# Output projection Wo moved from fp32 matmuls to a three-term float32r hi/lo split, with staging, splitting and phase-two ordering reworked

A Trainium2 kernel in raw Bass, reviewed for correctness before it was run.

## The reference

~~~python
import numpy as np
import jax
import jax.numpy as jnp
def _softmax(x, axis=-1):
    return jax.nn.softmax(x, axis=axis)
def _gelu(x):
    return jax.nn.gelu(x, approximate=True)
def _silu(x):
    return jax.nn.silu(x)
def _sigmoid(x):
    return jax.nn.sigmoid(x)
def _layernorm(x, axis=-1, eps=1e-05):
    m = jnp.mean(x, axis=axis, keepdims=True)
    v = jnp.var(x, axis=axis, keepdims=True)
    return (x - m) / jnp.sqrt(v + eps)
def _scatter_add(tgt, idx, src, axis=0):
    return tgt.at[idx].add(src)
def _segment_sum(src, seg, n):
    return jax.ops.segment_sum(src, seg, n)
kernel_name = 'mk_cond_resid_d4_seqx_r4_c012d0'
def setup_inputs(seed: int=0):
    np.random.seed(seed)
    _w = jnp.asarray
    def _rec_inputs():
        import jax
        import jax.numpy as jnp
        _rk = jax.random.key(seed)
        x = -0.000125 + 0.9999 * jax.random.normal(jax.random.fold_in(_rk, 1), (64, 64, 512), jnp.float32)
        _lenS = 64 - jax.random.randint(jax.random.fold_in(_rk, 7), (64,), 0, max(1, 64 // 4) + 1, jnp.int32)
        _lenS2 = 64 - jax.random.randint(jax.random.fold_in(_rk, 8), (64,), 0, max(1, 64 // 4) + 1, jnp.int32)
        itok_B_0_15 = jax.random.randint(jax.random.fold_in(_rk, 11), (64,), 0, 16, jnp.int32)
        itok_B_0_6 = jax.random.randint(jax.random.fold_in(_rk, 12), (64,), 0, 7, jnp.int32)
        itok_Bx257_0_4111 = jax.random.randint(jax.random.fold_in(_rk, 13), (64, 257), 0, 1028, jnp.int32)
        itok_B_37_3939 = jax.random.randint(jax.random.fold_in(_rk, 14), (64,), 37, 985, jnp.int32)
        itok_B_0_7 = jax.random.randint(jax.random.fold_in(_rk, 15), (64,), 0, 8, jnp.int32)
        fside_8xS_0 = -0.00162727 + 0.0609077 * jax.random.normal(jax.random.fold_in(_rk, 16), (8, 64), jnp.float32)
        return (x, itok_B_0_15, itok_B_0_6, itok_Bx257_0_4111, itok_B_37_3939, itok_B_0_7, fside_8xS_0)
    x, itok_B_0_15, itok_B_0_6, itok_Bx257_0_4111, itok_B_37_3939, itok_B_0_7, fside_8xS_0 = _rec_inputs()
    def _L0_cond_setup():
        import jax, jax.numpy as jnp
        import numpy as np
        key = jax.random.key(seed)
        k1, k2, k3, k4 = jax.random.split(key, 4)
        B, S, IN, OUT, E = (64, 64, 512, 512, 16)
        bound = 1.0 / np.sqrt(IN)
        x = jax.random.normal(k1, (B, S, IN), dtype=jnp.float32)
        idx = jax.random.randint(k2, (B,), 0, E, dtype=jnp.int64)
        W = jax.random.uniform(k3, (E, IN, OUT), dtype=jnp.float32, minval=-bound, maxval=bound)
        b = jnp.full((E, OUT), 0.1, dtype=jnp.float32)
        return {'x': x, 'id': idx, 'W': W, 'b': b}
    _L0_cond_all = _L0_cond_setup()
    _L0_cond_in = {k: v for k, v in _L0_cond_all.items() if k in ('W', 'b')}
    del _L0_cond_all
    def _L1_cond_setup():
        import jax, jax.numpy as jnp
        import numpy as np
        B, T, D_IN, D_OUT = (16, 512, 512, 512)
        N_ADAPTERS, RANK = (8, 16)
        key = jax.random.key(seed)
        k_x, k_w, k_a, k_b, k_s, k_idx = jax.random.split(key, 6)
        x = jax.random.normal(k_x, (B, T, D_IN), dtype=jnp.float32)
        W = jax.random.normal(k_w, (D_OUT, D_IN), dtype=jnp.float32) * (1.0 / np.sqrt(D_IN))
        A = jax.random.normal(k_a, (N_ADAPTERS, RANK, D_IN), dtype=jnp.float32) * 0.02
        Bm = jax.random.normal(k_b, (N_ADAPTERS, D_OUT, RANK), dtype=jnp.float32) * 0.02
        scalings = jnp.ones((N_ADAPTERS,), dtype=jnp.float32)
        adapter_idx = jax.random.randint(k_idx, (B,), 0, N_ADAPTERS, dtype=jnp.int32)
        return {'x': x, 'W': W, 'A': A, 'Bm': Bm, 'scalings': scalings, 'adapter_idx': adapter_idx}
    _L1_cond_all = _L1_cond_setup()
    _L1_cond_in = {k: v for k, v in _L1_cond_all.items() if k in ('W', 'A', 'Bm', 'scalings')}
    del _L1_cond_all
    def _L2_cond_setup():
        import jax, jax.numpy as jnp
        import numpy as np
        H, G, HD = (8, 4, 64)
        GSZ = H // G
        BLOCK = 16
        WINDOW = 256
        SCALE = 256.0 ** (-0.5)
        EPS = 1e-06
        THETA = 10000.0
        B, T, D = (16, 4, 512)
        NBLK = 257
        def _rms(x, scale):
            var = jnp.mean(x * x, axis=-1, keepdims=True)
            return x * jax.lax.rsqrt(var + EPS) * (1.0 + scale)
        def _rope(x, pos):
            half = HD // 2
            inv = 1.0 / THETA ** (jnp.arange(half, dtype=jnp.float32) / half)
            ang = pos[:, :, None].astype(jnp.float32) * inv
            cos = jnp.cos(ang)[:, None, :, :]
            sin = jnp.sin(ang)[:, None, :, :]
            x1, x2 = (x[..., :half], x[..., half:])
            return jnp.concatenate([x1 * cos - x2 * sin, x2 * cos + x1 * sin], axis=-1)
        key = jax.random.key(seed)
        ks = jax.random.split(key, 10)
        inv_d = 1.0 / np.sqrt(D)
        return {'x': jax.random.normal(ks[0], (B, T, D), jnp.float32), 'Wq': jax.random.normal(ks[1], (H * HD, D), jnp.float32) * inv_d, 'Wk': jax.random.normal(ks[2], (G * HD, D), jnp.float32) * inv_d, 'Wv': jax.random.normal(ks[3], (G * HD, D), jnp.float32) * inv_d, 'Wo': jax.random.normal(ks[4], (D, H * HD), jnp.float32) * inv_d, 'q_norm_scale': jax.random.normal(ks[5], (HD,), jnp.float32) * 0.02, 'k_norm_scale': jax.random.normal(ks[6], (HD,), jnp.float32) * 0.02, 'k_blocks': jax.random.normal(ks[7], (B * NBLK, G, BLOCK, HD), jnp.float32), 'v_blocks': jax.random.normal(ks[8], (B * NBLK, G, BLOCK, HD), jnp.float32), 'block_tables': jnp.arange(B * NBLK, dtype=jnp.int32).reshape(B, NBLK), 'kv_lens': jax.random.randint(ks[9], (B,), 0, 1024, dtype=jnp.int32)}
    _L2_cond_all = _L2_cond_setup()
    _L2_cond_in = {k: v for k, v in _L2_cond_all.items() if k in ('Wq', 'Wk', 'Wv', 'Wo', 'q_norm_scale', 'k_norm_scale', 'k_blocks', 'v_blocks')}
    del _L2_cond_all
    def _L3_cond_setup():
        import jax, jax.numpy as jnp
        import numpy as np
        B, C, T = (64, 64, 512)
        D, N = (64, 8)
        key = jax.random.key(seed)
        k_x, k_s, k_w, k_b = jax.random.split(key, 4)
        scale = 1.0 / np.sqrt(C)
        x = jax.random.normal(k_x, (B, C, T), dtype=jnp.float32)
        subjects = jax.random.randint(k_s, (B,), 0, N, dtype=jnp.int64)
        weights = jax.random.normal(k_w, (N, C, D), dtype=jnp.float32) * scale
        bias = jax.random.normal(k_b, (N, D), dtype=jnp.float32) * scale
        return {'x': x, 'subjects': subjects, 'weights': weights, 'bias': bias}
    _L3_cond_all = _L3_cond_setup()
    _L3_cond_in = {k: v for k, v in _L3_cond_all.items() if k in ('weights',)}
    del _L3_cond_all
    return {'x': x, 'itok_B_0_15': itok_B_0_15, 'itok_B_0_6': itok_B_0_6, 'itok_Bx257_0_4111': itok_Bx257_0_4111, 'itok_B_37_3939': itok_B_37_3939, 'itok_B_0_7': itok_B_0_7, 'fside_8xS_0': fside_8xS_0, 'L0_cond_W': _L0_cond_in['W'], 'L0_cond_b': _L0_cond_in['b'], 'L1_cond_W': _L1_cond_in['W'], 'L1_cond_A': _L1_cond_in['A'], 'L1_cond_Bm': _L1_cond_in['Bm'], 'L1_cond_scalings': _L1_cond_in['scalings'], 'L2_cond_Wq': _L2_cond_in['Wq'], 'L2_cond_Wk': _L2_cond_in['Wk'], 'L2_cond_Wv': _L2_cond_in['Wv'], 'L2_cond_Wo': _L2_cond_in['Wo'], 'L2_cond_q_norm_scale': _L2_cond_in['q_norm_scale'], 'L2_cond_k_norm_scale': _L2_cond_in['k_norm_scale'], 'L2_cond_k_blocks': _L2_cond_in['k_blocks'], 'L2_cond_v_blocks': _L2_cond_in['v_blocks'], 'L3_cond_weights': _L3_cond_in['weights']}
def reference(x, itok_B_0_15, itok_B_0_6, itok_Bx257_0_4111, itok_B_37_3939, itok_B_0_7, fside_8xS_0, L0_cond_W, L0_cond_b, L1_cond_W, L1_cond_A, L1_cond_Bm, L1_cond_scalings, L2_cond_Wq, L2_cond_Wk, L2_cond_Wv, L2_cond_Wo, L2_cond_q_norm_scale, L2_cond_k_norm_scale, L2_cond_k_blocks, L2_cond_v_blocks, L3_cond_weights):
    import jax
    import jax.numpy as jnp
    def _L0_cond_ref(x, id, W, b):
        import jax, jax.numpy as jnp
        import numpy as np
        Wg = W[id]
        bg = b[id]
        out = jnp.einsum('bsi,bio->bso', x, Wg) + bg[:, None, :]
        return out
    def _L1_cond_ref(x, W, A, Bm, scalings, adapter_idx):
        import jax, jax.numpy as jnp
        import numpy as np
        B, T, D_IN, D_OUT = (16, 512, 512, 512)
        N_ADAPTERS, RANK = (8, 16)
        H = jnp.einsum('btd,od->bto', x, W)
        A_b = A[adapter_idx]
        B_b = Bm[adapter_idx]
        s_b = scalings[adapter_idx]
        xa = jnp.einsum('btd,brd->btr', x, A_b)
        delta = jnp.einsum('btr,bor->bto', xa, B_b)
        delta = jax.lax.stop_gradient(delta * s_b[:, None, None])
        return H + delta
    def _L2_cond_ref(x, Wq, Wk, Wv, Wo, q_norm_scale, k_norm_scale, k_blocks, v_blocks, block_tables, kv_lens):
        import jax, jax.numpy as jnp
        import numpy as np
        H, G, HD = (8, 4, 64)
        GSZ = H // G
        BLOCK = 16
        WINDOW = 256
        SCALE = 256.0 ** (-0.5)
        EPS = 1e-06
        THETA = 10000.0
        B, T, D = (16, 4, 512)
        NBLK = 257
        def _rms(x, scale):
            var = jnp.mean(x * x, axis=-1, keepdims=True)
            return x * jax.lax.rsqrt(var + EPS) * (1.0 + scale)
        def _rope(x, pos):
            half = HD // 2
            inv = 1.0 / THETA ** (jnp.arange(half, dtype=jnp.float32) / half)
            ang = pos[:, :, None].astype(jnp.float32) * inv
            cos = jnp.cos(ang)[:, None, :, :]
            sin = jnp.sin(ang)[:, None, :, :]
            x1, x2 = (x[..., :half], x[..., half:])
            return jnp.concatenate([x1 * cos - x2 * sin, x2 * cos + x1 * sin], axis=-1)
        Bx, Tx, _ = x.shape
        q = jnp.einsum('btd,od->bto', x, Wq).reshape(Bx, Tx, H, HD).transpose(0, 2, 1, 3)
        k = jnp.einsum('btd,od->bto', x, Wk).reshape(Bx, Tx, G, HD).transpose(0, 2, 1, 3)
        v = jnp.einsum('btd,od->bto', x, Wv).reshape(Bx, Tx, G, HD).transpose(0, 2, 1, 3)
        q = _rms(q, q_norm_scale)
        k = _rms(k, k_norm_scale)
        pos = kv_lens[:, None] + jnp.arange(Tx, dtype=jnp.int32)
        q = _rope(q, pos)
        k = _rope(k, pos)
        slot = pos // BLOCK
        off = pos % BLOCK
        blk = jnp.take_along_axis(block_tables, slot, axis=1)
        k_blocks = k_blocks.at[blk, :, off, :].set(k.transpose(0, 2, 1, 3))
        v_blocks = v_blocks.at[blk, :, off, :].set(v.transpose(0, 2, 1, 3))
        k_all = k_blocks[block_tables].transpose(0, 2, 1, 3, 4).reshape(Bx, G, -1, HD)
        v_all = v_blocks[block_tables].transpose(0, 2, 1, 3, 4).reshape(Bx, G, -1, HD)
        S = k_all.shape[2]
        qg = q.reshape(Bx, G, GSZ, Tx, HD)
        scores = jnp.einsum('bghtd,bgsd->bghts', qg, k_all) * SCALE
        kpos = jnp.arange(S, dtype=jnp.int32)
        allowed = (kpos[None, None, :] <= pos[:, :, None]) & (kpos[None, None, :] > pos[:, :, None] - WINDOW)
        scores = jnp.where(allowed[:, None, None, :, :], scores, -jnp.inf)
        p = jax.nn.softmax(scores, axis=-1)
        o = jnp.einsum('bghts,bgsd->bghtd', p, v_all).reshape(Bx, H, Tx, HD)
        o = o.transpose(0, 2, 1, 3).reshape(Bx, Tx, H * HD)
        return jnp.einsum('bto,do->btd', o, Wo)
    def _L3_cond_ref(x, subjects, weights, bias):
        import jax, jax.numpy as jnp
        import numpy as np
        B, C, T = (64, 64, 512)
        D, N = (64, 8)
        w = weights[subjects]
        b = bias[subjects]
        out = jnp.einsum('bct,bcd->bdt', x, w)
        out = out + b[:, :, None]
        return out
    x = x + _L0_cond_ref(x, itok_B_0_15, L0_cond_W, L0_cond_b)
    x = x + _L1_cond_ref(x, L1_cond_W, L1_cond_A, L1_cond_Bm, L1_cond_scalings, itok_B_0_6)
    x = x + _L2_cond_ref(x, L2_cond_Wq, L2_cond_Wk, L2_cond_Wv, L2_cond_Wo, L2_cond_q_norm_scale, L2_cond_k_norm_scale, L2_cond_k_blocks, L2_cond_v_blocks, itok_Bx257_0_4111, itok_B_37_3939)
    x = x + _L3_cond_ref(x, itok_B_0_7, L3_cond_weights, fside_8xS_0)
    return x
_drawn_inputs = setup_inputs
def setup_inputs(seed=0):
    import zlib
    import numpy as np
    out = dict(_drawn_inputs(seed))
    spreads = {'L0_cond_b': (0.10000000149011612, 0.6), 'L1_cond_scalings': (1.0, 0.6)}
    factors = {'L2_cond_q_norm_scale': 8.0,
     'L2_cond_k_norm_scale': 64.0,
     'L2_cond_k_blocks': 3.181,
     'L2_cond_Wk': 4.945}
    for name, (base, spread) in spreads.items():
        noise = np.random.default_rng([zlib.crc32(name.encode()), seed]).standard_normal(out[name].shape)
        drawn = base * np.exp(spread * noise) if base else spread * noise
        out[name] = jnp.asarray(drawn.astype(out[name].dtype))
    for name, factor in factors.items():
        out[name] = (out[name] * factor).astype(out[name].dtype)
    return out
~~~

## The kernel before

This version passed the check below.

Parts that the change does not touch are left out, as marked.

~~~python
import concourse.bass as bass
from concourse import mybir
from contextlib import ExitStack
F32 = mybir.dt.float32
F32R = mybir.dt.float32r
I32 = mybir.dt.int32
ALU = mybir.AluOpType
ACT = mybir.ActivationFunctionType
AX = mybir.AxisListType
NB, T, D = 64, 64, 512
P = 128
DC = D // P
NP = NB // 2
NE, NA, RANK, NS = 16, 8, 16, 8
H, G, HD = 8, 4, 64
GP = G // 2
BLK, NSLOT, NBLK = 16, 257, 4112
WIN = 256
NK = WIN + T
KVD = 2 * G * HD
WSLOT = (WIN + T) // BLK + 1
NWIN = 254
RUNS = T // BLK + 1
NRUN = NB * RUNS
PREP_STEP = NP - 8
EPS = 1e-6
NONE = 60000
BIG = float(2.0 ** 100)
NEGLEN = WIN + WSLOT * BLK
BITS = 9
ROWLEN = NK + 2 ** BITS
def build(nc, a):
    ctx = ExitStack()
    with ctx:
        def sb(name, shape, dt=F32, scope=ctx):
            return scope.enter_context(nc.sbuf_tensor(name, shape, dt))
        def sem(name):
            return ctx.enter_context(nc.semaphore(name))
        new_rows = nc.dram_tensor("new_rows", (NB * T, KVD), F32).ap()
        x2_dram = nc.dram_tensor("x2_dram", (NP, P, D), F32).ap()
        q_dram = nc.dram_tensor("q_dram", (NB, P, GP * P), F32).ap()
        writer = nc.dram_tensor("writer", (NBLK, BLK), I32).ap()
        tok_dram = nc.dram_tensor("tok_dram", (NB, RUNS * BLK), F32).ap()
        blk_dram = nc.dram_tensor("blk_dram", (NB, RUNS), F32).ap()
# ... lines 45 to 89 left out
        ss = sb("ss", [P, 2, 12])
        rms = sb("rms", [P, 2, 12])
        tab = sb("tab", [P, 2, 2, 4, 32])
        rot_a = sb("rot_a", [P, 12, HD])
        rot_b = sb("rot_b", [P, 12, HD])
        rot = sb("rot", [P, 12, HD])
        q_rot = sb("q_rot", [P, 2, D])
        kv_out = sb("kv_out", [P, 2, KVD])
        q_t = sb("q_t", [P, 2, 2, DC, T])
        stage = sb("stage", [P, DC * (2 * D + KVD)])
        w1_stage = stage[:, 0:DC * D].rearrange("p (c n) -> p c n", c=DC)
        wqkv_stage = stage[:, DC * D:].rearrange("p (c n) -> p c n", c=DC)
        tok_row = stage[:, 0:NRUN * BLK].rearrange("p (r o) -> p r o", o=BLK)
        with ExitStack() as first:
            w1_hi, w1_lo = (sb(n, [P, DC, D], F32R, first) for n in ("w1_hi", "w1_lo"))
            wqkv_hi, wqkv_lo = (sb(n, [P, DC, D + KVD], F32R, first) for n in ("wqkv_hi", "wqkv_lo"))
            lora_a = sb("lora_a", [P, DC, P], F32, first)
            lora_b = sb("lora_b", [P, D], F32, first)
            x1t = sb("x1t", [P, DC, P], F32, first)
            x1t_hi, x1t_lo, x2t_hi, x2t_lo = (sb(n, [P, DC, P], F32R, first) for n in ("x1t_hi", "x1t_lo", "x2t_hi", "x2t_lo"))
        qpad = sb("qpad", [P, 4, G, P])
        wo = sb("wo", [P, DC, D])
        kt = sb("kt", [P, 2, GP, NK])
        big = sb("big", [P, 2 * 2 * G * NK])
        sm = big[:, 0:2 * G * NK].rearrange("p (s g n) -> p s g n", s=2, g=G)
        prob = big[:, 2 * G * NK:].rearrange("p (s g n) -> p s g n", s=2, g=G)
        mask = sb("mask", [P, 2, NK])
        neg_max = sb("neg_max", [P, 2, G])
        row_sum = sb("row_sum", [P, 2, G])
        recip = sb("recip", [P, 2, G])
        pt = sb("pt", [P, 2, 2, 2, P])
        pt2 = sb("pt2", [T, 2, 2, P])
        ot = sb("ot", [P, 2, DC, P])
        x2_in, x3, x4 = x_in, bias_in, x1
        bd = sb("bd", [P, 2, P])
        sbias = sb("sbias", [P, 2, 1])
        idx_now = sb("idx_now", [P, 4, 5], I32)
        kv = ring[:, :, 0:3 * KVD].rearrange("p s (c n) -> p s c n", c=3)
        ps = [ctx.enter_context(nc.psum_tensor(f"ps{i}", [P, 512], F32)) for i in range(8)]
        ps_l0, ps_t2, ps_t3, ps_t1, ps_q, ps_kv, ps_la, ps_l1 = ps
        ps_s, ps_kt, ps_pt, ps_pt2, ps_o, ps_x = ps[0:2], ps[2], ps[3:5], ps[5], ps[6], ps[7]
        ld_ids, ld_small, ld_w1, ld_wqkv, ld_late, ld_wo = (sem(n) for n in (
            "ld_ids", "ld_small", "ld_w1", "ld_wqkv", "ld_late", "ld_wo"))
        cols_i, win_idx_ready, win_loaded = sem("cols_i"), sem("win_idx_ready"), sem("win_loaded")
        dv = sem("dv")
        pool_set, gains_ready = sem("pool_set"), sem("gains_ready")
        runs_stored, runs_loaded, none_stored = sem("runs_stored"), sem("runs_loaded"), sem("none_stored")
        merged_ready, writer_stored, table_loaded = sem("merged_ready"), sem("writer_stored"), sem("table_loaded")
        rows_ready, idx_t, idx_ready = sem("rows_ready"), sem("idx_t"), sem("idx_ready")
        ld_in = [sem(f"ld_in{i}") for i in range(2)]
        ld_w0 = [sem(f"ld_w0{i}") for i in range(4)]
        l0_done, t1_done, la_done, h_done = sem("l0_done"), sem("t1_done"), sem("la_done"), sem("h_done")
        t2_done, qkv_done, t3_done = sem("t2_done"), sem("qkv_done"), sem("t3_done")
        x1_ready, xam_ready, x2_ready = sem("x1_ready"), sem("xam_ready"), sem("x2_ready")
        ss_ready, ab_ready = sem("ss_ready"), sem("ab_ready")
        w_hi_ready, w1_lo_ready, wqkv_lo_ready = sem("w_hi_ready"), sem("w1_lo_ready"), sem("wqkv_lo_ready")
        x1hi_ready, x1lo_ready, x2hi_ready, x2lo_ready = (sem(n) for n in ("x1hi_ready", "x1lo_ready", "x2hi_ready", "x2lo_ready"))
        x1t_ready, qt_ready, sqv_ready = sem("x1t_ready"), sem("qt_ready"), sem("sqv_ready")
        xb_ready, tab_ready, rms_a, rms_ready = sem("xb_ready"), sem("tab_ready"), sem("rms_a"), sem("rms_ready")
        rot_sum, rot_ready = sem("rot_sum"), sem("rot_ready")
        st_x2 = [sem(f"st_x2{i}") for i in range(2)]
        st_kv = [sem(f"st_kv{i}") for i in range(2)]
        st_q = [sem(f"st_q{i}") for i in range(2)]
        ld_q = [sem(f"ld_q{i}") for i in range(4)]
        ld_pair = [sem(f"ld_pair{i}") for i in range(2)]
        idx_copied = sem("idx_copied")
        g_old = [sem(f"g_old{i}") for i in range(4)]
        g_new = [sem(f"g_new{i}") for i in range(4)]
        s_done, kt_done, pt_done, pv_done = sem("s_done"), sem("kt_done"), sem("pt_done"), sem("pv_done")
        wo_done, l3_done = sem("wo_done"), sem("l3_done")
        mask_ready, sm_ready, recip_ready = sem("mask_ready"), sem("sm_ready"), sem("recip_ready")
        pt_ready, pt2_ready, ot_ready = sem("pt_ready"), sem("pt2_ready"), sem("ot_ready")
        x3_ready, x4_ready = sem("x3_ready"), sem("x4_ready")
        e_ready, kt_ready, prob_ready = sem("e_ready"), sem("kt_ready"), sem("prob_ready")
        st_out = [sem(f"st_out{i}") for i in range(2)]
        SMALL_DMAS = 10
        IN_DMAS = 6
        PAIR_DMAS = 5
        def loop(eng, step, slots, first, end, last):
            for n in range(first):
                step(n, n // slots, n % slots)
            with eng.Fori(first // slots, last // slots) as j:
                for s in range(slots):
                    step(j * slots + s, j, s)
            for n in range(last, end):
                step(n, n // slots, n % slots)
        def on(n, lag, count):
            return not isinstance(n, int) or 0 <= n - lag < count
        def wait(eng, semaphore, value):
            if not isinstance(value, int) or value > 0:
                eng.wait_ge(semaphore, value)
        waits_passed = {"pool": sem("pool_waits_passed"), "dve": sem("dve_waits_passed")}
        def wait_alone(eng, name, semaphore, value):
            wait(eng, semaphore, value)
            if not isinstance(value, int):
                eng.sem_inc(waits_passed[name], 1)
        block = ctx.enter_context(nc.Block())
        @block.sync
        def _(sp):
# ... lines 189 to 216 left out
            sp.dma_start(lora_a[:, :, :], a["la"]).then_inc(ld_w1, 16)
            sp.dma_start(w1_stage, a["w1"]).then_inc(ld_w1, 16)
            sp.dma_start(lora_b[:, :], a["lb"]).then_inc(ld_w1, 16)
            load_in(1, 0, 1)
# ... lines 221 to 240 left out
            sp.wait_ge(cols_i, 1)
            sp.dma_start(tok_dram, tok1[0:NB, :]).then_inc(runs_stored, 16)
            sp.dma_start(blk_dram, win_f[0:NB, 1, 0:RUNS]).then_inc(runs_stored, 16)
            sp.wait_ge(runs_stored, 32)
            sp.wait_ge(w1_lo_ready, 1)
            sp.wait_ge(wqkv_lo_ready, 1)
            sp.dma_start(tok_row.rearrange("p r o -> p (r o)"), tok_dram.rearrange("b n -> (b n)").partition_broadcast(P)).then_inc(
                runs_loaded, 16)
            sp.dma_start(blk_row[:, :], blk_dram.rearrange("b n -> (b n)").partition_broadcast(P)).then_inc(runs_loaded, 16)
            with sp.Fori(2, NP // 2) as j:
                for s in range(2):
                    phase_one(j * 2 + s, j, s)
            for k in range(NP, NP + 4):
                phase_one(k, k // 2, k % 2)
            sp.wait_ge(h_done, NP)
            sp.dma_start(wo[:, :, :], a["wo"]).then_inc(ld_wo, 16)
            for s in range(2):
                sp.wait_ge(st_q[s], NP // 2 * 16)
                sp.wait_ge(st_x2[s], NP // 2 * 16)
            sp.wait_ge(pool_set, 3)
            def load_queries(b, s):
                wait(sp, s_done, b * G - 3 * G if not isinstance(b, int) or b >= 4 else 0)
                src = q_dram[bass.ds(b, 1)].rearrange("o p (g m) -> (o p) g m", g=GP)
                for q in range(2):
                    dst = qpad[HD * q:HD * q + HD, s, :, :].rearrange("p (g q) m -> p g q m", q=2)[:, :, q, :]
                    sp.dma_start(dst, src[HD * q:HD * q + HD]).then_inc(ld_q[s], 16)
            for b in range(2):
                load_queries(b, b)
            def phase_two(b, j, s):
                if on(b, -2, NB):
                    load_queries(b + 2, (s + 2) % 4)
                if s % 2 == 0 and on(b, 6, NB):
                    k, t = (b // 2 if isinstance(b, int) else j * 2 + s // 2) - 3, 1 - s // 2
                    sp.wait_ge(x4_ready, k + 1)
                    sp.dma_start(a["out"][bass.ds(k, 1)].rearrange("o p d -> (o p) d"), x4[:, t, :]).then_inc(st_out[t], 16)
                if s % 2 == 0 and on(b, 2, NB):
                    k, t = (b // 2 if isinstance(b, int) else j * 2 + s // 2) - 1, 1 - s // 2
                    wait(sp, x4_ready, k - 1)
                    sp.dma_start(x2_in[:, t, :], x2_dram[bass.ds(k, 1)].rearrange("o p d -> (o p) d")).then_inc(ld_pair[t], 16)
# ... lines 280 to 292 left out
        def _(pool):
# ... lines 294 to 299 left out
            def store_writers():
                pool.wait_ge(none_stored, 16)
                pool.wait_ge(merged_ready, 1)
                for m in range(3):
                    n = P if m < 2 else NB
# ... lines 305 to 316 left out
            def split_wqkv():
                pool.wait_ge(w_hi_ready, 2)
                nc.gpsimd.tensor_tensor(wqkv_lo[:, :, :], wqkv_stage, wqkv_hi[:, :, :].bitcast(F32), ALU.subtract).then_inc(wqkv_lo_ready, 1)
            SIDE = {0: split_wqkv, PREP_STEP + 3: store_writers}
            for n in range(3):
# ... lines 322 to 350 left out
            pool.wait_ge(l0_done, NP)
            pool.wait_ge(h_done, NP)
            pool.wait_ge(qkv_done, NP)
            nc.gpsimd.memset(bd[:, :, :], 0.0)
            nc.gpsimd.memset(qpad[:, :, :, :], 0.0).then_inc(pool_set, 1)
            def gather_old(b, j, s):
                wait_alone(pool, "pool", pv_done, 2 * b - 6 if not isinstance(b, int) or b >= 4 else 0)
                nc.gpsimd.tensor_copy(idx_now[:, s, :], idx[:, bass.ds(b, 1), :].rearrange("p o n -> p (o n)")).then_inc(idx_copied, 1)
                wait_alone(pool, "pool", idx_copied, b + 1)
# ... lines 360 to 385 left out
        def _(pe):
            def phase_one(k, j, s):
                r = 1 - s
                if on(k, 0, NP):
# ... lines 390 to 393 left out
                    for c in range(DC):
                        for h in range(2):
                            last = nc.tensor.matmul(ps_l0[T * h:T * h + T, :], xt[:, s, c, T * h:T * h + T],
                                                    ring[:, 2 * s + h, c * D:(c + 1) * D], start=(c == 0), stop=(c == DC - 1))
                    last.then_inc(l0_done, 1)
                if on(k, 1, NP):
                    pe.wait_ge(x2_ready, k)
                    wait(pe, x2lo_ready, k - 1)
                    for c in range(DC):
                        last = nc.tensor.transpose(ps_t2[:, c * P:(c + 1) * P], x2[:, r, c * P:(c + 1) * P], ident[:, :])
                    last.then_inc(t2_done, 1)
                if isinstance(k, int) and k == NP:
                    pe.wait_ge(rows_ready, 1)
                    pe.wait_ge(x1hi_ready, NP)
                    for c in range(3):
                        n = P if c < 2 else T
                        last = nc.tensor.transpose(ps_t1[0:n, c * P:(c + 1) * P], rows[1][:, c * P:c * P + n], ident[:, :])
                    last.then_inc(idx_t, 1)
                if on(k, 2, NP):
                    pe.wait_ge(rot_ready, k - 1)
                    wait(pe, qt_ready, k - 2)
                    for c in range(DC):
                        last = nc.tensor.transpose(ps_t3[:, c * P:(c + 1) * P], q_rot[:, s, c * P:(c + 1) * P], ident[:, :])
                    last.then_inc(t3_done, 1)
                if on(k, 0, NP):
                    pe.wait_ge(x1_ready, k + 1)
# ... lines 420 to 422 left out
                    for c in range(DC):
                        last = nc.tensor.transpose(ps_t1[:, c * P:(c + 1) * P], x1[:, s, c * P:(c + 1) * P], ident[:, :])
                    last.then_inc(t1_done, 1)
                if on(k, 1, NP):
                    pe.wait_ge(x2hi_ready, k)
# ... lines 428 to 437 left out
                    for ps_out, n0 in ((ps_q, 0), (ps_kv, D)):
                        for c in range(DC):
                            nc.tensor.matmul(ps_out[:, :], x2t_lo[:, c, :], wqkv_hi[:, c, n0:n0 + D], start=False, stop=False)
                        for c in range(DC):
                            last = nc.tensor.matmul(ps_out[:, :], x2t_hi[:, c, :], wqkv_lo[:, c, n0:n0 + D], start=False, stop=(c == DC - 1))
                    last.then_inc(qkv_done, 1)
                if on(k, 0, NP):
                    pe.wait_ge(x1t_ready, k + 1)
                    wait(pe, xam_ready, k)
                    for c in range(DC):
                        last = nc.tensor.matmul(ps_la[:, 0:P], lora_a[:, c, :], x1t[:, c, :], start=(c == 0), stop=(c == DC - 1))
                    last.then_inc(la_done, 1)
                    wait(pe, x2_ready, k)
                    if isinstance(k, int) and k == 0:
# ... lines 452 to 459 left out
                    pe.wait_ge(xam_ready, k + 1)
                    nc.tensor.matmul(ps_l1[:, :], xam[:, s, :], lora_b[:, :], start=False, stop=True).then_inc(h_done, 1)
            loop(pe, phase_one, 2, 4, NP + 2, NP)
            pe.wait_ge(idx_ready, 1)
# ... lines 464 to 468 left out
            def transpose_keys(b, j, s, p):
# ... lines 470 to 473 left out
                for c in range(3):
                    n = P if c < 2 else T
                    last = nc.tensor.transpose(ps_kt[:, c * P:c * P + n], kv[0:n, s, c, p * P:(p + 1) * P], ident[0:n, 0:n])
                last.then_inc(kt_done, 1)
            for p in range(GP):
                transpose_keys(0, 0, 0, p)
            def phase_two(b, j, s):
                r = (s - 1) % 4
                first_half, second_half = s % 2 == 1 and on(b, 3, NB), s % 2 == 0 and on(b, 4, NB)
                pair = (b // 2 if isinstance(b, int) else j * 2 + s // 2) - (1 if s % 2 else 2)
                pair_s = (s // 2 + s % 2) % 2
                def scores(g):
                    wait(pe, sm_ready, G * b + g - 1)
                    if g % 2 == 0:
                        pe.wait_ge(kt_ready, 2 * b + g // 2 + 1)
                    if g == 0:
                        pe.wait_ge(ld_q[s], 32 * (j + 1))
                    nc.tensor.matmul(ps_s[g % 2][:, 0:NK], qpad[:, s, g, :], kt[:, s % 2, g // 2, :],
                                     start=True, stop=True).then_inc(s_done, 1)
                def transpose_probs(p):
# ... lines 494 to 496 left out
                    for q in range(2):
                        for c in range(3):
                            n = P if c < 2 else T
                            dst = ps_pt[p][:, (q * 2 + c) * P:(q * 2 + c + 1) * P] if c < 2 else \
                                ps_pt2[0:T, (p * 2 + q) * P:(p * 2 + q + 1) * P]
                            last = nc.tensor.transpose(dst, prob[:, r % 2, 2 * p + q, c * P:c * P + n], ident[:, :])
                    last.then_inc(pt_done, 1)
                def values(p):
                    pe.wait_ge(pt_ready, 2 * b - 1 + p)
                    pe.wait_ge(pt2_ready, 2 * b - 1 + p)
                    if p == 0:
                        wait(pe, ot_ready, b - 1)
                    for c in range(3):
                        n = P if c < 2 else T
                        for q in range(2):
                            rhs = pt[:, p, q, c, :] if c < 2 else pt2[:, p, q, :]
                            v0 = G * HD + (2 * p + q) * HD
                            last = nc.tensor.matmul(ps_o[HD * q:HD * q + HD, p * P:(p + 1) * P], kv[0:n, r, c, v0:v0 + HD], rhs,
                                                    start=(c == 0), stop=(c == 2))
                    last.then_inc(pv_done, 1)
                def project(chunks):
                    for c in chunks:
                        last = nc.tensor.matmul(ps_x[:, :], ot[:, pair_s, c, :], wo[:, c, :], start=(c == 0), stop=(c == DC - 1))
                    return last
                if on(b, 0, NB):
                    scores(0)
                    scores(1)
                if on(b, 1, NB):
                    transpose_probs(0)
                if on(b, 0, NB):
                    scores(2)
                    scores(3)
                if on(b, -1, NB):
                    transpose_keys(b + 1, j + (s == 3), (s + 1) % 4, 0)
                if on(b, 1, NB):
                    transpose_probs(1)
                if first_half:
                    pe.wait_ge(ot_ready, 2 * pair + 2)
                    if isinstance(b, int) and b == 3:
                        pe.wait_ge(ld_wo, 16)
                    wait(pe, x4_ready, pair)
                    project(range(DC // 2))
                if second_half:
                    project(range(DC // 2, DC)).then_inc(wo_done, 1)
                if on(b, 1, NB):
                    values(0)
                if on(b, -1, NB):
                    transpose_keys(b + 1, j + (s == 3), (s + 1) % 4, 1)
                if second_half:
                    pe.wait_ge(x3_ready, pair + 1)
                    pe.wait_ge(ld_pair[pair_s], PAIR_DMAS * 16 * j)
                    nc.tensor.matmul(ps_x[:, :], bd[:, pair_s, :], x3[:, pair_s, :], start=True, stop=True).then_inc(l3_done, 1)
                if on(b, 1, NB):
                    values(1)
            loop(pe, phase_two, 4, 4, NB + 3, NB - 4)
        @block.scalar
        def _(act):
            act.wait_ge(ld_w1, 4 * 16)
            nc.scalar.activation(w1_hi[:, :, :], w1_stage, ACT.Copy).then_inc(w_hi_ready, 1)
            def phase_one(k, j, s):
                r = 1 - s
                if on(k, 1, NP):
                    act.wait_ge(t2_done, k)
                    wait(act, qkv_done, k - 1)
                    nc.scalar.activation(x2t_hi[:, :, :].rearrange("p c t -> p (c t)"), ps_t2[:, :], ACT.Copy).then_inc(x2hi_ready, 1)
                if on(k, 2, NP):
                    act.wait_ge(t3_done, k - 1)
                    wait(act, st_q[s], 16 * j - 16)
                    nc.scalar.activation(q_t[:, s, :, :, :], ps_t3[:, :].rearrange("p (c h t) -> p h c t", c=DC, h=2),
                                         ACT.Copy).then_inc(qt_ready, 1)
                if on(k, 0, NP):
                    act.wait_ge(t1_done, k + 1)
                    wait(act, h_done, k)
                    nc.scalar.activation(x1t_hi[:, :, :].rearrange("p c t -> p (c t)"), ps_t1[:, :], ACT.Copy).then_inc(x1hi_ready, 1)
                    nc.scalar.activation(x1t[:, :, :].rearrange("p c t -> p (c t)"), ps_t1[:, :], ACT.Copy).then_inc(x1t_ready, 1)
                if isinstance(k, int) and k == 0:
                    act.wait_ge(ld_wqkv, 3 * 16)
                    nc.scalar.activation(wqkv_hi[:, :, :], wqkv_stage, ACT.Copy).then_inc(w_hi_ready, 1)
                if on(k, 2, NP):
                    act.wait_ge(qt_ready, k - 1)
                    act.dma_start(q_dram[bass.ds(k * 2 - 4, 2)].rearrange("h p n -> p h n"),
                                  q_t[:, s, :, :, :].rearrange("p h c t -> p h (c t)")).then_inc(st_q[s], 16)
                if on(k, 1, NP):
                    act.wait_ge(qkv_done, k)
                    wait(act, ss_ready, k - 1)
                    nc.scalar.activation(sq[:, 0:8, :].rearrange("p g d -> p (g d)"), ps_q[:, :], ACT.Square)
                    nc.scalar.activation(sq[:, 8:12, :].rearrange("p g d -> p (g d)"), ps_kv[:, 0:256], ACT.Square)
                    wait(act, st_kv[r], 16 * (j - 1 + s))
                    nc.scalar.activation(kv_out[:, r, 256:512], ps_kv[:, 256:512], ACT.Copy).then_inc(sqv_ready, 1)
            loop(act, phase_one, 2, 4, NP + 2, NP)
            def copy_keys(b, s, p):
                act.wait_ge(kt_done, 2 * b + p + 1)
                wait(act, s_done, G * b - G if not isinstance(b, int) or b >= 2 else 0)
                nc.scalar.activation(kt[:, s % 2, p, :], ps_kt[:, 0:NK], ACT.Copy).then_inc(kt_ready, 1)
            for p in range(GP):
                copy_keys(0, 0, p)
            def phase_two(b, j, s):
                def exps(g):
                    act.wait_ge(sm_ready, G * b + g + 1)
                    wait(act, pt_done, 2 * b - 2)
                    nc.scalar.activation(prob[:, s % 2, g, :], sm[:, s % 2, g, :], ACT.Exp, bias=neg_max[:, s % 2, g:g + 1],
                                         scale=-1.0, accum_out=row_sum[:, s % 2, g:g + 1]).then_inc(e_ready, 1)
                def copy_own(p):
                    act.wait_ge(pt_done, 2 * b - 1 + p)
                    wait(act, pv_done, 2 * b - 3 + p)
                    nc.scalar.activation(pt2[:, p, :, :].rearrange("p q t -> p (q t)"),
                                         ps_pt2[0:T, p * 2 * P:(p + 1) * 2 * P], ACT.Copy).then_inc(pt2_ready, 1)
                if on(b, 0, NB):
                    exps(0)
                    exps(1)
                if on(b, 1, NB):
                    copy_own(0)
                if on(b, 0, NB):
                    exps(2)
                if on(b, 1, NB):
                    copy_own(1)
                if on(b, 0, NB):
                    exps(3)
                if on(b, -1, NB):
                    copy_keys(b + 1, s + 1, 0)
                    copy_keys(b + 1, s + 1, 1)
            loop(act, phase_two, 4, 4, NB + 1, NB - 4)
        @block.vector
        def _(dve):
            chain = [0]
            def link(ins):
                chain[0] += 1
                ins.then_inc(dv, 1)
                dve.wait_ge(dv, chain[0])
            V = nc.vector
            BCOL, ACOL, BROW, R0 = 0, 1, 2, 3
            dve.wait_ge(ld_small, SMALL_DMAS * 16)
            link(V.tensor_scalar(icol[:, 1:2], icol[:, 0:1], BLK - 1, None, ALU.bitwise_and))
            link(V.tensor_scalar(icol[:, 2:3], icol[:, 0:1], float(WIN), 0.0, ALU.subtract, ALU.max))
            link(V.tensor_scalar(icol[:, 3:4], icol[:, 2:3], 4, None, ALU.logical_shift_right))
            link(V.tensor_scalar(icol[:, 6:7], icol[:, 0:1], 4, None, ALU.logical_shift_right))
# ... lines 633 to 640 left out
            link(V.tensor_copy(scol[:, 3:4], icol[:, 1:2]))
            link(V.tensor_scalar(tmp1[:, :], mrow[:, :], scol[:, 3:4], None, ALU.subtract))
            link(V.tensor_scalar(tok1[:, :], tmp1[:, :], fcols[:, BCOL:BCOL + 1], None, ALU.add))
            link(V.scalar_tensor_tensor(tok1[:, :], tmp1[:, :], 0.0, tok1[:, :], ALU.is_ge, ALU.mult))
# ... lines 645 to 652 left out
            dve.wait_ge(w_hi_ready, 1)
            V.tensor_tensor(w1_lo[:, :, :], w1_stage, w1_hi[:, :, :].bitcast(F32), ALU.subtract).then_inc(w1_lo_ready, 1)
            def take_tables():
                dve.wait_ge(win_loaded, 32)
                link(V.tensor_copy(win_f[:, :, :], win_i[:, :, :]))
                V.tensor_copy(scol[:, 5:6], scol[:, 3:4]).then_inc(cols_i, 1)
                for m in range(3):
                    for h in range(2 if m < 2 else 1):
                        link(V.tensor_copy(run_col[T * h:T * h + T, m:m + 1], win_f[T * h:T * h + T, 1, 2 * m + h:2 * m + h + 1]))
            def merge_runs(m):
# ... lines 663 to 673 left out
                if m == 2:
                    V.tensor_copy(scol[:, 6:7], scol[:, 3:4]).then_inc(merged_ready, 1)
            def make_rows():
                link(V.memset(rows[0][:, NEGLEN:], 0.0))
# ... lines 678 to 697 left out
            SIDE = {2: take_tables, NP - 1: make_rows, NP: take_indices}
            for m in range(3):
                SIDE[PREP_STEP + m] = lambda m=m: merge_runs(m)
            def phase_one(k, j, s):
# ... lines 702 to 708 left out
                if on(k, 1, NP):
                    dve.wait_ge(x2hi_ready, k)
                    V.tensor_tensor(x2t_lo[:, :, :].rearrange("p c t -> p (c t)"), ps_t2[:, :],
                                    x2t_hi[:, :, :].rearrange("p c t -> p (c t)").bitcast(F32), ALU.subtract).then_inc(x2lo_ready, 1)
                if on(k, 0, NP):
                    dve.wait_ge(x1t_ready, k + 1)
                    V.tensor_tensor(x1t_lo[:, :, :], x1t[:, :, :], x1t_hi[:, :, :].bitcast(F32), ALU.subtract).then_inc(x1lo_ready, 1)
                if isinstance(k, int) and k in SIDE:
                    SIDE[k]()
                if on(k, 0, NP):
                    dve.wait_ge(la_done, k + 1)
                    wait(dve, h_done, k - 1)
                    V.tensor_tensor(xam[:, s, :].rearrange("p (h t) -> p h t", h=2), ps_la[:, 0:P].rearrange("p (h t) -> p h t", h=2),
                                    lora_mask[:, bass.ds(k * 2, 2)].unsqueeze(2).to_broadcast([P, 2, T]), ALU.mult).then_inc(xam_ready, 1)
                if on(k, 1, NP):
# ... lines 724 to 730 left out
                    for w, src, g0, n in ((0, ps_q, 0, 8), (1, ps_kv, 8, 4)):
# ... lines 732 to 735 left out
                        V.tensor_tensor(rot_b[:, g0:g0 + n, 0:32], u[:, :, 32:64], t[:, 2, :].unsqueeze(1).to_broadcast([P, n, 32]), ALU.mult)
                        last = V.tensor_tensor(rot_b[:, g0:g0 + n, 32:64], u[:, :, 0:32], t[:, 3, :].unsqueeze(1).to_broadcast([P, n, 32]),
                                               ALU.mult)
                    last.then_inc(ab_ready, 1)
                if on(k, 0, NP):
                    dve.wait_ge(h_done, k + 1)
                    wait(dve, t2_done, k - 1)
                    wait(dve, st_x2[s], 16 * j)
                    V.tensor_tensor(x2[:, s, :], ps_l1[:, :], x1[:, s, :], ALU.add).then_inc(x2_ready, 1)
            loop(dve, phase_one, 2, 4, NP + 2, PREP_STEP)
            def make_mask(b, s):
                wait(dve, sm_ready, G * b - G)
                V.scalar_tensor_tensor(mask[:, s % 2, :], neg_iota[:, :], thr[:, bass.ds(b, 1)], band[:, :],
                                       ALU.add, ALU.max).then_inc(mask_ready, 1)
            dve.wait_ge(ld_late, 2 * 16)
            make_mask(0, 0)
            def phase_two(b, j, s):
                def copy_probs(p):
                    dve.wait_ge(pt_done, 2 * b - 1 + p)
                    wait(dve, pv_done, 2 * b - 3 + p)
                    V.tensor_copy(pt[:, p, :, :, :].rearrange("p q c t -> p (q c t)"), ps_pt[p][:, :]).then_inc(pt_ready, 1)
                def copy_outputs():
                    pair = (b - 1) // 2 if isinstance(b, int) else j * 2 + (s - 1) // 2
                    dve.wait_ge(pv_done, 2 * b)
                    wait(dve, wo_done, pair - 1)
                    h = (s - 1) % 2
                    V.tensor_copy(ot[:, ((s - 1) % 4) // 2, :, T * h:T * h + T],
                                  ps_o[:, 0:2 * P].rearrange("p (c t) -> p c t", c=2 * GP)).then_inc(ot_ready, 1)
                turn = s % 2 == 0 and on(b, 4, NB)
                pair, pair_s = (b // 2 if isinstance(b, int) else j * 2 + s // 2) - 2, s // 2
                def masked(g):
                    dve.wait_ge(s_done, G * b + g + 1)
                    wait_alone(dve, "dve", e_ready, G * b + g - 2 * G + 1)
                    V.tensor_tensor_reduce(sm[:, s % 2, g, :], ps_s[g % 2][:, 0:NK], mask[:, s % 2, :], 1.0, 3.0e38,
                                           ALU.add, ALU.min, accum_out=neg_max[:, s % 2, g:g + 1]).then_inc(sm_ready, 1)
                if on(b, 0, NB):
                    dve.wait_ge(mask_ready, b + 1)
                    masked(0)
                    masked(1)
                if on(b, 1, NB):
# ... lines 776 to 787 left out
                        V.tensor_scalar(prob[:, s % 2, g, :], prob[:, s % 2, g, :], recip[:, s % 2, g:g + 1], None,
                                        ALU.mult).then_inc(prob_ready, 1)
                if turn:
                    dve.wait_ge(wo_done, pair + 1)
                    dve.wait_ge(ld_pair[pair_s], PAIR_DMAS * 16 * j)
                    V.tensor_tensor(x3[:, pair_s, :], ps_x[:, :], x2_in[:, pair_s, :], ALU.add).then_inc(x3_ready, 1)
                if turn:
                    dve.wait_ge(l3_done, pair + 1)
                    dve.wait_ge(x3_ready, pair + 1)
                    wait(dve, st_out[pair_s], 16 * (j - 1))
                    V.scalar_tensor_tensor(x4[:, pair_s, :], ps_x[:, :], sbias[:, pair_s, 0:1], x3[:, pair_s, :],
                                           ALU.add, ALU.add).then_inc(x4_ready, 1)
                if on(b, 1, NB):
                    copy_outputs()
                if on(b, -1, NB):
                    make_mask(b + 1, s + 1)
            loop(dve, phase_two, 4, 8, NB + 3, NB - 4)
def kernel(x, itok_B_0_15, itok_B_0_6, itok_Bx257_0_4111, itok_B_37_3939, itok_B_0_7, fside_8xS_0, L0_cond_W, L0_cond_b,
           L1_cond_W, L1_cond_A, L1_cond_Bm, L1_cond_scalings, L2_cond_Wq, L2_cond_Wk, L2_cond_Wv, L2_cond_Wo,
           L2_cond_q_norm_scale, L2_cond_k_norm_scale, L2_cond_k_blocks, L2_cond_v_blocks, L3_cond_weights):
    import numpy as np
    import concourse.bacc as bacc
    from concourse.bass_utils import run_bass_kernel_spmd
    A = np.ascontiguousarray
    x = np.asarray(x)
    ids = np.stack([np.asarray(itok_B_0_15), np.asarray(itok_B_0_7), np.asarray(itok_B_37_3939)])[None]
    table = np.asarray(itok_Bx257_0_4111)
    padded = np.concatenate([table, np.repeat(table[:, -1:], NWIN + WSLOT - 1 - NSLOT, axis=1)], axis=1)
    windows = np.lib.stride_tricks.sliding_window_view(padded, WSLOT, axis=1)
    wq = np.asarray(L2_cond_Wq).reshape(GP, 2, 2, HD, DC, P).transpose(5, 4, 0, 2, 1, 3)
    wo = np.asarray(L2_cond_Wo).reshape(D, GP, 2, 2, HD).transpose(2, 4, 1, 3, 0)
    kvrows = np.concatenate([np.asarray(t).transpose(0, 2, 1, 3).reshape(NBLK * BLK, G * HD)
                             for t in (L2_cond_k_blocks, L2_cond_v_blocks)], axis=1)
    arrays = {
# ... lines 822 to 837 left out
        "wv": A(np.asarray(L2_cond_Wv).reshape(G * HD, DC, P).transpose(2, 1, 0)),
        "wo": A(wo.reshape(P, DC, D)),
        "kvrows": A(kvrows),
        "w3": A(np.asarray(L3_cond_weights)),
# ... lines 842 to 865 left out
    aps = {n: nc.dram_tensor("in_" + n, v.shape, mybir.dt.from_np(v.dtype), kind="ExternalInput").ap() for n, v in arrays.items()}
    aps["out"] = nc.dram_tensor("out", (NP, P, D), F32, kind="ExternalOutput").ap()
# ... lines 868 to 871 left out
~~~

## The change

The output projection replaces each fp32 matmul with three float32r products, hi·hi, hi·lo and lo·hi, as the earlier projections already do. Wo is loaded into the idle front of `stage` once the run merge has finished with it. ScalarE then rounds it into `wo_hi`, and VectorE forms the remainder `wo_lo`. The attention output in `ps_o` is split the same way, with ScalarE writing `ot_hi` and VectorE writing `ot_lo`. `ot_ready` now means that both halves exist.

~~~diff
--- before.py
+++ after.py
@@ -98,8 +98,9 @@
         q_t = sb("q_t", [P, 2, 2, DC, T])
         stage = sb("stage", [P, DC * (2 * D + KVD)])
         w1_stage = stage[:, 0:DC * D].rearrange("p (c n) -> p c n", c=DC)
         wqkv_stage = stage[:, DC * D:].rearrange("p (c n) -> p c n", c=DC)
+        wo_stage = w1_stage
         tok_row = stage[:, 0:NRUN * BLK].rearrange("p (r o) -> p r o", o=BLK)
         with ExitStack() as first:
             w1_hi, w1_lo = (sb(n, [P, DC, D], F32R, first) for n in ("w1_hi", "w1_lo"))
             wqkv_hi, wqkv_lo = (sb(n, [P, DC, D + KVD], F32R, first) for n in ("wqkv_hi", "wqkv_lo"))
@@ -107,9 +108,9 @@
             lora_b = sb("lora_b", [P, D], F32, first)
             x1t = sb("x1t", [P, DC, P], F32, first)
             x1t_hi, x1t_lo, x2t_hi, x2t_lo = (sb(n, [P, DC, P], F32R, first) for n in ("x1t_hi", "x1t_lo", "x2t_hi", "x2t_lo"))
         qpad = sb("qpad", [P, 4, G, P])
-        wo = sb("wo", [P, DC, D])
+        wo_hi, wo_lo = (sb(n, [P, DC, D], F32R) for n in ("wo_hi", "wo_lo"))
         kt = sb("kt", [P, 2, GP, NK])
         big = sb("big", [P, 2 * 2 * G * NK])
         sm = big[:, 0:2 * G * NK].rearrange("p (s g n) -> p s g n", s=2, g=G)
         prob = big[:, 2 * G * NK:].rearrange("p (s g n) -> p s g n", s=2, g=G)
@@ -118,9 +119,9 @@
         row_sum = sb("row_sum", [P, 2, G])
         recip = sb("recip", [P, 2, G])
         pt = sb("pt", [P, 2, 2, 2, P])
         pt2 = sb("pt2", [T, 2, 2, P])
-        ot = sb("ot", [P, 2, DC, P])
+        ot_hi, ot_lo = (sb(n, [P, 2, DC, P], F32R) for n in ("ot_hi", "ot_lo"))
         x2_in, x3, x4 = x_in, bias_in, x1
         bd = sb("bd", [P, 2, P])
         sbias = sb("sbias", [P, 2, 1])
         idx_now = sb("idx_now", [P, 4, 5], I32)
@@ -141,8 +142,9 @@
         l0_done, t1_done, la_done, h_done = sem("l0_done"), sem("t1_done"), sem("la_done"), sem("h_done")
         t2_done, qkv_done, t3_done = sem("t2_done"), sem("qkv_done"), sem("t3_done")
         x1_ready, xam_ready, x2_ready = sem("x1_ready"), sem("xam_ready"), sem("x2_ready")
         ss_ready, ab_ready = sem("ss_ready"), sem("ab_ready")
+        wo_hi_ready, wo_lo_ready, othi_ready = sem("wo_hi_ready"), sem("wo_lo_ready"), sem("othi_ready")
         w_hi_ready, w1_lo_ready, wqkv_lo_ready = sem("w_hi_ready"), sem("w1_lo_ready"), sem("wqkv_lo_ready")
         x1hi_ready, x1lo_ready, x2hi_ready, x2lo_ready = (sem(n) for n in ("x1hi_ready", "x1lo_ready", "x2hi_ready", "x2lo_ready"))
         x1t_ready, qt_ready, sqv_ready = sem("x1t_ready"), sem("qt_ready"), sem("sqv_ready")
         xb_ready, tab_ready, rms_a, rms_ready = sem("xb_ready"), sem("tab_ready"), sem("rms_a"), sem("rms_ready")
@@ -249,12 +251,12 @@
             sp.dma_start(blk_row[:, :], blk_dram.rearrange("b n -> (b n)").partition_broadcast(P)).then_inc(runs_loaded, 16)
             with sp.Fori(2, NP // 2) as j:
                 for s in range(2):
                     phase_one(j * 2 + s, j, s)
+            sp.wait_ge(merged_ready, 1)
+            sp.dma_start(wo_stage, a["wo"]).then_inc(ld_wo, 16)
             for k in range(NP, NP + 4):
                 phase_one(k, k // 2, k % 2)
-            sp.wait_ge(h_done, NP)
-            sp.dma_start(wo[:, :, :], a["wo"]).then_inc(ld_wo, 16)
             for s in range(2):
                 sp.wait_ge(st_q[s], NP // 2 * 16)
                 sp.wait_ge(st_x2[s], NP // 2 * 16)
             sp.wait_ge(pool_set, 3)
@@ -515,9 +517,11 @@
                                                     start=(c == 0), stop=(c == 2))
                     last.then_inc(pv_done, 1)
                 def project(chunks):
                     for c in chunks:
-                        last = nc.tensor.matmul(ps_x[:, :], ot[:, pair_s, c, :], wo[:, c, :], start=(c == 0), stop=(c == DC - 1))
+                        for n, (o_part, w_part) in enumerate(((ot_hi, wo_hi), (ot_hi, wo_lo), (ot_lo, wo_hi))):
+                            last = nc.tensor.matmul(ps_x[:, :], o_part[:, pair_s, c, :], w_part[:, c, :],
+                                                    start=(c == 0 and n == 0), stop=(c == DC - 1 and n == 2))
                     return last
                 if on(b, 0, NB):
                     scores(0)
                     scores(1)
@@ -532,9 +536,10 @@
                     transpose_probs(1)
                 if first_half:
                     pe.wait_ge(ot_ready, 2 * pair + 2)
                     if isinstance(b, int) and b == 3:
-                        pe.wait_ge(ld_wo, 16)
+                        pe.wait_ge(wo_hi_ready, 1)
+                        pe.wait_ge(wo_lo_ready, 1)
                     wait(pe, x4_ready, pair)
                     project(range(DC // 2))
                 if second_half:
                     project(range(DC // 2, DC)).then_inc(wo_done, 1)
@@ -587,8 +592,12 @@
             def copy_keys(b, s, p):
                 act.wait_ge(kt_done, 2 * b + p + 1)
                 wait(act, s_done, G * b - G if not isinstance(b, int) or b >= 2 else 0)
                 nc.scalar.activation(kt[:, s % 2, p, :], ps_kt[:, 0:NK], ACT.Copy).then_inc(kt_ready, 1)
+            act.wait_ge(ld_wo, 16)
+            act.wait_ge(h_done, NP)
+            act.wait_ge(qkv_done, NP)
+            nc.scalar.activation(wo_hi[:, :, :], wo_stage, ACT.Copy).then_inc(wo_hi_ready, 1)
             for p in range(GP):
                 copy_keys(0, 0, p)
             def phase_two(b, j, s):
                 def exps(g):
@@ -614,8 +623,15 @@
                     exps(3)
                 if on(b, -1, NB):
                     copy_keys(b + 1, s + 1, 0)
                     copy_keys(b + 1, s + 1, 1)
+                if on(b, 1, NB):
+                    pair = (b - 1) // 2 if isinstance(b, int) else j * 2 + (s - 1) // 2
+                    h = (s - 1) % 2
+                    act.wait_ge(pv_done, 2 * b)
+                    wait(act, wo_done, pair - 1)
+                    nc.scalar.activation(ot_hi[:, ((s - 1) % 4) // 2, :, T * h:T * h + T],
+                                         ps_o[:, 0:2 * P].rearrange("p (c t) -> p c t", c=2 * GP), ACT.Copy).then_inc(othi_ready, 1)
             loop(act, phase_two, 4, 4, NB + 1, NB - 4)
         @block.vector
         def _(dve):
             chain = [0]
@@ -748,20 +764,20 @@
                 V.scalar_tensor_tensor(mask[:, s % 2, :], neg_iota[:, :], thr[:, bass.ds(b, 1)], band[:, :],
                                        ALU.add, ALU.max).then_inc(mask_ready, 1)
             dve.wait_ge(ld_late, 2 * 16)
             make_mask(0, 0)
+            dve.wait_ge(wo_hi_ready, 1)
+            V.tensor_tensor(wo_lo[:, :, :], wo_stage, wo_hi[:, :, :].bitcast(F32), ALU.subtract).then_inc(wo_lo_ready, 1)
             def phase_two(b, j, s):
                 def copy_probs(p):
                     dve.wait_ge(pt_done, 2 * b - 1 + p)
                     wait(dve, pv_done, 2 * b - 3 + p)
                     V.tensor_copy(pt[:, p, :, :, :].rearrange("p q c t -> p (q c t)"), ps_pt[p][:, :]).then_inc(pt_ready, 1)
-                def copy_outputs():
-                    pair = (b - 1) // 2 if isinstance(b, int) else j * 2 + (s - 1) // 2
-                    dve.wait_ge(pv_done, 2 * b)
-                    wait(dve, wo_done, pair - 1)
-                    h = (s - 1) % 2
-                    V.tensor_copy(ot[:, ((s - 1) % 4) // 2, :, T * h:T * h + T],
-                                  ps_o[:, 0:2 * P].rearrange("p (c t) -> p c t", c=2 * GP)).then_inc(ot_ready, 1)
+                def split_outputs():
+                    dve.wait_ge(othi_ready, b)
+                    h, t = (s - 1) % 2, ((s - 1) % 4) // 2
+                    V.tensor_tensor(ot_lo[:, t, :, T * h:T * h + T], ps_o[:, 0:2 * P].rearrange("p (c t) -> p c t", c=2 * GP),
+                                    ot_hi[:, t, :, T * h:T * h + T].bitcast(F32), ALU.subtract).then_inc(ot_ready, 1)
                 turn = s % 2 == 0 and on(b, 4, NB)
                 pair, pair_s = (b // 2 if isinstance(b, int) else j * 2 + s // 2) - 2, s // 2
                 def masked(g):
                     dve.wait_ge(s_done, G * b + g + 1)
@@ -796,12 +812,12 @@
                     dve.wait_ge(x3_ready, pair + 1)
                     wait(dve, st_out[pair_s], 16 * (j - 1))
                     V.scalar_tensor_tensor(x4[:, pair_s, :], ps_x[:, :], sbias[:, pair_s, 0:1], x3[:, pair_s, :],
                                            ALU.add, ALU.add).then_inc(x4_ready, 1)
-                if on(b, 1, NB):
-                    copy_outputs()
                 if on(b, -1, NB):
                     make_mask(b + 1, s + 1)
+                if on(b, 1, NB):
+                    split_outputs()
             loop(dve, phase_two, 4, 8, NB + 3, NB - 4)
 def kernel(x, itok_B_0_15, itok_B_0_6, itok_Bx257_0_4111, itok_B_37_3939, itok_B_0_7, fside_8xS_0, L0_cond_W, L0_cond_b,
            L1_cond_W, L1_cond_A, L1_cond_Bm, L1_cond_scalings, L2_cond_Wq, L2_cond_Wk, L2_cond_Wv, L2_cond_Wo,
            L2_cond_q_norm_scale, L2_cond_k_norm_scale, L2_cond_k_blocks, L2_cond_v_blocks, L3_cond_weights):
~~~

## The check

The check is the build for the chip, then a run in the instruction-level simulator with its race detector on. The run must end, and the outputs must be finite and agree with the reference within bounds. The ways it can end:

A. it passes
B. a data race: two accesses to the same memory (SBUF, PSUM or DRAM) that nothing orders, a PSUM bank conflict among them
C. a semaphore race: a wait that different increments can meet, or an increment or clear that is not ordered with a wait and can change what the wait sees
D. deadlock or hang: instructions wait on each other for ever, whether the build finds the cycle, the simulator stops, or the run times out
E. NaN or inf turns up in an output or on the way
F. wrong values: finite, but they differ from the reference by more than the check allows
G. a read of memory that was never written or still holds another tile's data, or an access out of bounds
H. the build refuses the kernel: no space, an operand or instruction that the hardware rules do not allow, or a check of the builder such as low-precision accumulation
I. the chip stops the program with an error

## The review, before the run

**Staging buffer.** `wo_stage` is `stage[:, 0:2048]`. It overlaps `w1_stage` and the first part of `tok_row` (320·16 = 5120 columns).
- The `tok_row` load already waits for `w1_lo_ready` and `wqkv_lo_ready`.
- Its readers are the merges at VectorE steps 24 to 26. `merged_ready` rises after the last one, and SP now waits for it.
- SP waits after its step 31. Step 26 of VectorE should need no SP step from 32 on, because SP's tail is only four steps. No cycle is seen.
- The bodies of `merge_runs` and `make_rows` are hidden. `store_writers` already relies on the same semaphore for merge results.

**Aliases of the `first` scope.** Stack placement in bytes per partition gives these overlaps:
- `wo_hi` at 8192–16384 lies over `w1_lo`.
- `wo_lo` at 16384–24576 lies over `wqkv_hi`.
- `kt` and `big` (24576–50176) lie over `wqkv_*` and the head of `lora_a`.
- `mask` (50176–52736) lies over `lora_a` and `lora_b`.
- `pt` and `pt2` lie over `lora_b` and `x1t*`.
- `ot_hi` (from 58976) lies over `x1t_lo` and `x2t_*`.

ScalarE waits `h_done, NP` and `qkv_done, NP` before its first new write, which closes `wo_hi`, `kt`, `prob`, `row_sum`, `pt2` and `ot_hi`. `wo_lo` follows `wo_hi_ready`. The early `make_mask(0, 0)` is covered because VectorE passed `dve.wait_ge(h_done, k + 1)` at k = 31, and TensorE finishes in order.

**Removed SP wait on `h_done`.** `qpad` and `x2_in` loads still follow `pool_set` 3. Pool raises that only after `l0_done`, `h_done` and `qkv_done`.

**`ps_o`.** TensorE writes it, ScalarE reads after `pv_done, 2 * b`, and VectorE reads after `othi_ready, b`. The next `values(0)` waits `ot_ready, b-1`, so the three engines take turns in the bank. The PSUM page says even two reads by different engines collide in one bank and quadrant, and the `othi_ready` wait prevents that.

**`ot` slots.** Pair p is written at steps 2p+1 and 2p+2, then read at 2p+3 and 2p+4. ScalarE's `wo_done, pair - 1` means pair−2 has been projected. That projection waited on `ot_ready`, so the VectorE read of `ot_hi` is ordered too. `ot_lo` inherits the order through `othi_ready`.

**Counts.** ScalarE runs steps 0–64 and splits at 1–64, giving 64 `othi_ready` and 64 `ot_ready`. The last projection, at step 65, asks for 2·31+2 = 64. At j = 1, s = 0 the wait on `wo_done` is a register value of 0, which is trivially met. At s = 0, `(s - 1) // 2` gives −1, the correct pair.

**Deadlock.** ScalarE now ends step b waiting for `values(1)`. That needs, among others, `pt_ready`, `pt2_ready` and, on even steps, `x3_ready`. These three come earlier in step b on their engines, and `copy_keys` precedes the new wait. `make_mask` moved ahead of `split_outputs` and needs only `sm_ready` 4b.

**Accumulation and dtypes.**
- `start` is set only at c = 0, n = 0 and `stop` only at c = 3, n = 2. The group keeps `ps_x` to itself between halves.
- Operands are float32r on both sides with fp32 PSUM, as in the QKV path.
- `split_outputs` has one PSUM input.
- Only lo·lo is dropped, as in the earlier projections.

**Least trust: SBUF space.** The second-phase set grows from about 56,000 to about 68,300 bytes, past the 63,488 of `first`. The peak rises by roughly 4.8 KiB. The SBUF page gives about 208 KiB usable; the visible tensors plus estimates for the hidden ones come to about 200 KB, so it should fit, but the hidden allocations keep this from being closed.

Chances: A 82%, B 4%, C 2%, D 3%, E 1%, F 2%, G 1%, H 5%, I 0%.

Forecast: A

## The result

The version passed the check.

## Which parts matter

Each of these was run through the same check:

- the change without its part at lines 536 to 591 (from `pe.wait_ge(ld_wo, 16)`) of the kernel before: deadlocked ("DeadlockException: Deadlock detected! / simulate(): machine quiescent with 19 timeline(s) still parked — deadlock: /   core 0 I-1549: parked on SemWait { wait: SyncWait { sync_type: semaphore, id: 182, ant_name: Some("pv_done"), wait_mode: sem_ge_reg, wait_value: None, wait_reg: Some("Pool_tmp_1546") }, receive_overhead_ns: 8 }")
- the change without its part at lines 618 to 752 (from `loop(act, phase_two, 4, 4, NB + 1, NB - 4)`) of the kernel before: deadlocked ("DeadlockException: Deadlock detected! / simulate(): machine quiescent with 6 timeline(s) still parked — deadlock: /   core 0 I-1587: parked on SemWait { wait: SyncWait { sync_type: semaphore, id: 182, ant_name: Some("pv_done"), wait_mode: sem_ge_reg, wait_value: None, wait_reg: Some("Pool_tmp_1584") }, receive_overhead_ns: 8 }")

## Why

**Two runs take away increments that remaining waits need.** Both left-out parts end in a missing increment, not a cycle.

The part at lines 536 to 591 holds the only increment of `wo_hi_ready`: `nc.scalar.activation(wo_hi[:, :, :], wo_stage, ACT.Copy).then_inc(wo_hi_ready, 1)`.
- The waiter still in the code is `dve.wait_ge(wo_hi_ready, 1)`, which stands after `make_mask(0, 0)` and before VectorE's phase-two loop. No instruction is left to raise it.
- VectorE therefore never reaches `masked(0)`, and `sm_ready` stays 0. ScalarE's `exps(0)` waits for 1, and TensorE's `scores(2)` at b = 0 waits for 1.
- The printed Pool wait on `pv_done` is a later victim, because `values` never runs far enough.

The part at lines 618 to 752 holds the only increment of `othi_ready` (ScalarE's `ot_hi` copy) and the write of `wo_lo` with `wo_lo_ready`.
- `split_outputs` is still there and stands last in VectorE's step. At b = 1 it waits for `othi_ready` 1, which never comes.
- VectorE stops, so `sm_ready` holds at no more than 8. TensorE's `scores(2)` at b = 2 needs 9, so TensorE never reaches the `wo_lo_ready` wait at b = 3.
- The missing `othi_ready` is therefore enough to explain this hang.

**Order in `ps_o`.** TensorE writes it. ScalarE reads it after `act.wait_ge(pv_done, 2 * b)`, and VectorE after `dve.wait_ge(othi_ready, b)`. TensorE overwrites it only after `wait(pe, ot_ready, b - 1)`. Had VectorE waited on `pv_done` instead, it could have read `ot_hi` too early and shared the bank with ScalarE (not run).

**Staging.** `wo_stage` lies over the front of `tok_row`. SP's `sp.wait_ge(merged_ready, 1)` keeps the Wo load behind the merges. ScalarE then waits `ld_wo`, and VectorE's read of `wo_stage` is ordered through `wo_hi_ready`. Issuing the load before the merges have finished could overwrite run tokens still in use (not run).

**Reused SBUF.** By the stack layout, `wo_hi` covers `w1_lo` and `wo_lo` covers the first half of `wqkv_hi`. ScalarE's `act.wait_ge(h_done, NP)` and `act.wait_ge(qkv_done, NP)` precede the first write, and `wo_lo` follows `wo_hi_ready`. The `qkv_done` wait repeats one that ScalarE already makes at k = 32, since `on(k, 1, NP)` holds there. Whether the `h_done` wait alone is needed was not run.

**Slots and counts.** ScalarE splits at steps 1 to 64, so `othi_ready` and `ot_ready` each reach 64. The last projection starts at step 65 and asks for `2 * pair + 2` = 64. `wait(act, wo_done, pair - 1)` lets a slot be rewritten only after the pair two earlier has been projected.

**New coupling.** ScalarE now waits for `values(1)` of its own step. Its `copy_keys` calls come before that wait, and TensorE's `transpose_keys(b + 1, ..., 1)` comes before `values(1)`. Putting the split ahead of `copy_keys` might close a cycle; the waits inside `transpose_keys` are left out above, and this was not run.

**Accumulation.** `start` is true once and `stop` once over the twelve matmuls of a pair, although the group is cut into two halves. A start per chunk would drop partial sums (not run).

**Not settled.** The pass shows that space, values and ordering hold together. It does not show the error margin, nor which of the new waits are needed: the two runs removed increments and left waits for them standing.

## On a chip

The simulator pass leaves open whether the chip rounds a ScalarE copy into float32r, and multiplies float32r operands, as the simulator does; nothing shown settles this. The Trainium skill page "PSUM — Partial Sum Buffer" says that two engines on one bank and quadrant collide, reads included. The code's `pv_done`, `othi_ready` and `ot_ready` waits keep the engines apart in `ps_o`, but no chip run is shown.

## The review in hindsight

The forecast of A was right. The deciding steps were the three-engine chain on `ps_o` ("the `othi_ready` wait prevents that"), the 64-against-64 count, and the observation that `copy_keys` precedes ScalarE's new wait. The two hangs test little of this: by the code, VectorE stops at its `wo_hi_ready` or `othi_ready` wait once the increments are gone, which shows that those waits hold VectorE back, not that they are enough or that each is needed.

The place named least trustworthy, SBUF space, was a fair choice. The visible tensors give about 68,300 bytes for the second-phase set against 63,488, and the rest was hidden. The build's acceptance closes it.

One step could have been spelled out. The review never states that VectorE's read of `wo_stage` has no `ld_wo` wait of its own and is ordered through ScalarE's wait and `wo_hi_ready`. The conclusion is unaffected.

## What to carry to other kernels

When one copy is split between two engines, find the single increment behind each new wait and check that every later consumer of both halves waits on the last of the two writers. The two runs above show that a missing increment can hang the whole run, and that the wait in the message can belong to an engine far downstream. Trace back to the wait that an engine actually reaches and that nothing raises. When a wait is added at the end of an engine's step, list what the awaited engine needs first and check that this engine issues it earlier.
